# A change to a kernel

A Trainium2 kernel in raw Bass. Each change is traced through the code before it is run; then its result is given, and at the end why.

## The inputs

From the reference program:

~~~python
kernel_name = 'mk_recurrent_d2_jaxref_r8_bc4d9f'
~~~

The reference program's inputs, by name, type and shape:

~~~text
L0_attn_x: float32 [16, 256, 128]
L0_attn_gamma: float32 [128]
L0_attn_w_q: float32 [128, 1024]
L0_attn_w_kv: float32 [128, 2048]
L0_attn_null_kv: float32 [16, 4, 64]
L0_attn_q_scale: float32 [64]
L0_attn_k_scale: float32 [64]
L0_attn_w_out: float32 [1024, 128]
L0_ffn_gate_W: float32 [128, 8]
L0_ffn_gate_b: float32 [8]
L0_ffn_W1: float32 [8, 128, 512]
L0_ffn_b1: float32 [8, 512]
L0_ffn_W2: float32 [8, 512, 128]
L0_ffn_b2: float32 [8, 128]
L1_attn_Wq: float32 [128, 128]
L1_attn_Wk: float32 [128, 128]
L1_attn_Wv: float32 [128, 128]
L1_attn_Wfc: float32 [128, 128]
L1_attn_bfc: float32 [128]
L1_attn_gamma: float32 [128]
L1_attn_beta: float32 [128]
L1_ffn_Wg: float32 [128, 8]
L1_ffn_W1: float32 [8, 128, 512]
L1_ffn_b1: float32 [8, 512]
L1_ffn_W2: float32 [8, 512, 128]
L1_ffn_b2: float32 [8, 128]
~~~

## The kernel

This version passes the check below. Parts that the changes do not touch are left out, as marked.

~~~python
import concourse.bass as bass
from concourse import mybir
from contextlib import ExitStack
F32, I32 = mybir.dt.float32, mybir.dt.int32
ACT, ALU, AX = mybir.ActivationFunctionType, mybir.AluOpType, mybir.AxisListType
NB, N, D = 16, 256, 128
P = 128
T = NB * N
NT = T // P
H, DH = 16, 64
HC = H // 2
NNULL = 2
E, DFF = 8, 512
FC = DFF // P
BLK = 256
# ... lines 16 to 24 left out
RSQRT_MAGIC = float(0x5F3759DF)
NTHR = T // BLK
C_ID, C_TRI, C_NB, C_M1, C_W8, C_RS, C_THR, C_JJ = 0, 128, 256, 320, 576, 584, 840, 856
C_END = C_JJ + (NBLK1 + 1)
GROUPS = [(0, [8 * (g // 2) + g % 2 + 2 * k for k in range(4)]) for g in range(4)] + \
# ... lines 30 to 48 stand in the diff
    ye = nc.dram_tensor("expert_out", (NBLK1 * BLK, D), F32).ap()
    x_v = a["L0_attn_x"].rearrange("b (t p) d -> p (b t) d", p=P)
    out_v = a["out"].rearrange("b (t p) d -> p (b t) d", p=P)
    ctx = ExitStack()
    with ctx:
# ... lines 54 to 57 left out
        bank = [ctx.enter_context(nc.psum_tensor(f"bank{i}", [P, 512], F32)) for i in range(8)]
        RING, SBANK, OBANK, MISC, TRB = bank[0:2], bank[2:4], bank[4:6], bank[6], bank[7]
        const = sb("const", [P, C_END])
        ident, tri = const[:, C_ID:C_ID + P], const[:, C_TRI:C_TRI + P]
# ... lines 62 to 64 left out
        XN = sb("XN", [P, NT, D])
# ... lines 66 to 71 left out
        nkT = small[:, 16:48]
        bfc = small[:, 48:176]
        MV = small[:, 176:240].rearrange("p (n s) -> p n s", s=2)
# ... lines 75 to 82 left out
        at = [0]
        def take(n, rows=P):
            at[0] += n
            assert at[0] <= ARENA, at[0]
            return arena[0:rows, at[0] - n:at[0]]
        raw = take(2 * 4 * 512).rearrange("p (t n) -> p t n", t=2)
        qkn = take(2 * 4 * 512).rearrange("p (t n) -> p t n", t=2)
        sq = take(2 * 512).rearrange("p (i n) -> p i n", i=2)
        qT = take(2 * HC * N).rearrange("p (i c n) -> p i c n", i=2, c=HC)
        kT = take(2 * HC * N).rearrange("p (i c n) -> p i c n", i=2, c=HC)
        Vt = take(2 * 2 * H * DH).rearrange("p (i t n) -> p i t n", i=2, t=2)
# ... lines 94 to 110 stand in the diff
        nm = take(32)
# ... lines 112 to 117 stand in the diff
        attn_end = at[0]
        XN2 = raw_flat = arena[:, 0:NT * D].rearrange("p (t n) -> p t n", t=NT)
        XNT = arena[:, NT * D:2 * NT * D]
        zeros = arena[:, 2 * NT * D:2 * NT * D + 512]
        at[0] = 0
        GA = take(2 * NT * D).rearrange("p (k t n) -> p k t n", k=2, t=NT)
        XN1T = take(NT * D)
        AO = take(NT * D).rearrange("p (t n) -> p t n", t=NT)
# ... lines 126 to 145 left out
        LG0 = arena[:, route0_at:route0_at + 3400]
        S = {n: sem(n) for n in (
# ... lines 148 to 154 stand in the diff
            "ye_full", "ye_evac", "stored0", "stored1", *[f"gathered{q}" for q in range(8)], "silu_done", "x_back", "x1_ready",
            "l1w_in", "qkv1_full", "qk1_evac", "v1_evac", "s1_full", "ttr1_done", "exp1_done", "pt1_full",
            "pt1_evac", "o1_full", "rd1_done", "o1_done", "xa1_in0", "xa1_in1", "ao_ready", "ao_T", "ao_evac",
            "fc_full", "attn1_done", "gate_exp", "out_ready", "out_done", "wexp")}
        class Chain:
            def __init__(self, eng, s):
                self.eng, self.s, self.n = eng, s, 0
            def __call__(self, ins):
# ... lines 163 to 178 stand in the diff
                with eng.Fori(0, n) as i:
                    body(i * 2 + first, first % 2)
                    body(i * 2 + (first + 1), (first + 1) % 2)
            if (last - first + 1) % 2:
                body(last, last % 2)
# ... lines 184 to 192 left out
        def layer_norm(v, link, src, dst, i0, n, done):
            for i in range(i0, i0 + n):
                ins = v.bn_stats(ST6[:, i], src[:, i])
            link(ins)
            for i in range(i0, i0 + n):
                ins = v.bn_aggr(MV[:, i], ST6[:, i])
# ... lines 199 to 202 left out
            for i in range(i0, i0 + n):
                v.tensor_scalar(dst[:, i], src[:, i], MV[:, i, 0:1], RSTD[:, i:i + 1],
                                ALU.subtract, ALU.mult).then_inc(done, 1)
        def route(v, link, layer, mem, M1, M2):
# ... lines 207 to 269 left out
            for k in range(nch):
                M = (M1, M2)[k]
# ... lines 272 to 316 left out
            def step(j, q, more=True):
                p = q % 2
                sp.wait_ge(S["ye_evac"], j + (base + 1))
                dst = ye[bass.ds(j * BLK, BLK), :].rearrange("(t p) d -> p t d", p=P)
                sp.dma_start(dst, yb[:, p].rearrange("p (t d) -> p t d", t=2)).then_inc(S[f"stored{p}"], 16)
                if more:
                    load_block(j + NBUF, q)
# ... lines 324 to 329 left out
        def ffn_tensor(pe, nblk, base, counts):
            XT, HB, YB = bank[0:2], bank[2:6], bank[6:8]
# ... lines 332 to 352 left out
            def step(j, q, i, more=2):
                if more >= 2:
                    turn(j + 2, (q + 2) % NBUF, i + (q + 2) // NBUF)
                if more >= 1:
                    up(j + 1, (q + 1) % NBUF)
                down(j, q)
# ... lines 359 to 367 left out
        def ffn_scalar(act, nblk, base, counts):
            HB = bank[2:6]
# ... lines 370 to 378 left out
        def ffn_vector(v, nblk, base, counts):
            XT, YB = bank[0:2], bank[6:8]
# ... lines 381 to 393 left out
            def step(j, q, i, more=True):
                if more:
                    evac_x(j + 2, q % 2)
                add_b2(j, q, i)
# ... lines 398 to 417 left out
        def _(sp):
# ... lines 419 to 422 left out
            sp.dma_start(gateb, a["L0_ffn_gate_b"].unsqueeze(0).to_broadcast([P, E])).then_inc(S["gate_in"], 16)
            sp.dma_start(gamma0, a["L0_attn_gamma"].unsqueeze(1)).then_inc(S["gate_in"], 16)
            sp.dma_start(gw0, a["L0_ffn_gate_W"]).then_inc(S["gate_in"], 16)
            for h in range(2):
                sp.dma_start(qscale[64 * h:64 * h + 64], a["L0_attn_q_scale"].unsqueeze(1)).then_inc(S["w_in"], 16)
                sp.dma_start(kscale[64 * h:64 * h + 64], a["L0_attn_k_scale"].unsqueeze(1)).then_inc(S["w_in"], 16)
            sp.dma_start(nkp, a["nkp"]).then_inc(S["w_in"], 16)
# ... lines 430 to 436 stand in the diff
                         zeros[:, 0:(512 if (NBLK1 * 2 * D) % 512 == 0 else 256)].unsqueeze(1).to_broadcast(
                             [P, NBLK1 * 2 * D // (512 if (NBLK1 * 2 * D) % 512 == 0 else 256), (512 if (NBLK1 * 2 * D) % 512 == 0 else 256)])).then_inc(S["xe_zero"], 16)
            def load_xa(b, p):
                sp.dma_start(xa[:, p], RA[:, RB(b)]).then_inc(S[f"xa_in{p}"], 16)
            sp.wait_ge(S["tok2_evac"], NT // 4)
# ... lines 442 to 455 stand in the diff
            for w, name in ((wq1, "L1_attn_Wq"), (wk1, "L1_attn_Wk"), (wv1, "L1_attn_Wv"), (wfc, "L1_attn_Wfc")):
                sp.dma_start(w, a[name]).then_inc(S["l1w_in"], 16)
            sp.dma_start(gamma1, a["L1_attn_gamma"].unsqueeze(1)).then_inc(S["l1w_in"], 16)
            sp.dma_start(beta1, a["L1_attn_beta"].unsqueeze(1)).then_inc(S["l1w_in"], 16)
            sp.dma_start(bfc, a["L1_attn_bfc"].unsqueeze(0).to_broadcast([P, D])).then_inc(S["l1w_in"], 16)
# ... lines 461 to 480 left out
        def _(pool):
            pool.memset(zeros, 0.0).then_inc(S["zero_done"], 1)
# ... lines 483 to 525 stand in the diff
            scatter_rows(pool, 1)
# ... lines 527 to 534 left out
        def _(pe):
            def gate_logits(layer, first, gw, XT):
                def logits(g):
                    pe.wait_ge(S["tok_evac"], first + g + 1)
                    for i in range(4 * g, 4 * g + 4):
                        mm = pe.matmul(MISC[:, E * i:E * i + E], XT[:, P * i:P * i + P], gw, start=True, stop=True)
                    return mm
                for g in range(NT // 4):
                    pe.wait_ge(S["xn_ready"], layer * NT + 4 * g + 4)
                    if g >= 2:
                        pe.wait_ge(S["tok_evac"], first + g - 1)
                    for i in range(4):
                        mm = pe.transpose(RING[g % 2][:, P * i:P * i + P], XN[:, 4 * g + i, :], ident)
                    mm.then_inc(S["tok_T"], 1)
                    if layer == 0:
# ... lines 550 to 552 left out
                        for i in range(4):
                            mm = pe.transpose(OBANK[g % 2][:, P * i:P * i + P], XN2[:, 4 * g + i, :], ident)
                        mm.then_inc(S["tok2_T"], 1)
# ... lines 556 to 558 left out
            def ranks(layer, M1, M2):
                pe.wait_ge(S["mask_ready"], (1, 3)[layer])
                for k, M in enumerate((M1, M2)[:1 + layer]):
                    pe.matmul(SBANK[0][:, 256 * k:256 * k + 256], tri, M, start=True, stop=True)
                    mm = pe.matmul(SBANK[1][:, 256 * k:256 * k + 256], ones[:, :], M, start=True, stop=True)
                mm.then_inc(S["rank_full"], 1)
            pe.wait_ge(S["const_in"], 16)
            pe.wait_ge(S["ones_ready"], 1)
# ... lines 567 to 590 stand in the diff
                    r = 64 * (h % 2)
# ... lines 592 to 610 stand in the diff
                pe.wait_ge(S["pt_evac"], b * NG + (g + 1))
# ... lines 612 to 695 stand in the diff
            pe.wait_ge(S["ye_evac"], NBLK0)
# ... lines 697 to 699 left out
            QK, VB, SC, PT, OB = bank[0], bank[1], bank[4], bank[5], bank[6]
            def qkv1(b, p, n):
# ... lines 702 to 704 left out
                for t in range(2):
                    mm = pe.matmul(VB[:, t * D:(t + 1) * D], xa1[:, p, t * P:(t + 1) * P], wv1, start=True, stop=True)
                mm.then_inc(S["qkv1_full"], 1)
# ... lines 708 to 712 left out
            def weigh1(b, p):
                pe.wait_ge(S["exp1_done"], b + 1)
                for k in range(3):
                    mm = pe.transpose(PT[:, P * k:P * k + P], p1b[:, p, P * k:P * k + P], ident)
                mm.then_inc(S["pt1_full"], 1)
                pe.wait_ge(S["pt1_evac"], b + 1)
                for t, k, j in ((0, 0, 0), (1, 1, 0), (1, 2, 1)):
                    mm = pe.matmul(OB[:, t * D:(t + 1) * D], pt1[:, P * k:P * k + P],
# ... lines 721 to 742 left out
            def fc(g):
# ... lines 744 to 746 left out
                for i in range(4):
                    mm = pe.matmul(bank[6 + g % 2][:, P * i:P * i + P], XN1T[:, 512 * g + P * i:512 * g + P * i + P], wfc,
                                   start=True, stop=True)
                mm.then_inc(S["fc_full"], 1)
            pe.wait_ge(S["o1_done"], NB)
            for g in range(NT // 4):
# ... lines 753 to 755 left out
                for i in range(4):
                    mm = pe.transpose(bank[4 + g % 2][:, P * i:P * i + P], AO[:, 4 * g + i, :], ident)
                mm.then_inc(S["ao_T"], 1)
# ... lines 759 to 764 left out
        def _(act):
# ... lines 766 to 774 stand in the diff
                    ins = act.activation(dst, src[:, :], ACT.Copy)
                elif kind == "qk":
                    t, k = n // 4, n % 4
                    s4 = src[:, :].rearrange("p (c n) -> p c n", c=4)
                    if k < 2:
                        ins = act.activation(qT[:, p, 4 * k:4 * k + 4, t * P:(t + 1) * P], s4, ACT.Copy, scale=qscale)
# ... lines 781 to 786 stand in the diff
                t, heads = GROUPS[g]
# ... lines 788 to 794 stand in the diff
            def nm_t(t, h):
                return nm[:, 16 * t + h:16 * t + h + 1]
            def den_t(t, h):
                return den[:, 16 * t + h:16 * t + h + 1]
# ... lines 799 to 829 stand in the diff
                g = GA[:, 0, 4 * q:4 * q + 4, :]
# ... lines 831 to 833 left out
            for g in range(NT // 4):
                act.wait_ge(S["tok_T"], NT // 4 + g + 1)
                act.activation(XN1T[:, 512 * g:512 * g + 512], RING[g % 2][:, :], ACT.Copy).then_inc(S["tok_evac"], 1)
            act.wait_ge(S["gate_exp"], 1)
            act.activation(R1, R2, ACT.Exp).then_inc(S["wexp"], 1)
# ... lines 839 to 867 left out
        def _(v):
            link = Chain(v, S["dve_step"])
            for h in range(2):
                v.wait_ge(S[f"x_in{h}"], 16)
                i0, n = h * NT // 2, NT // 2
                layer_norm(v, link, RS_, XN, i0, n, S["xn_ready"])
                v.wait_ge(S["xn_ready"], i0 + n)
# ... lines 875 to 880 left out
            v.wait_ge(S["w_in"], 16 * 10)
            R = 2 * H
            link(v.tensor_scalar(T1[:, 0:1], qscale, kscale, 8.0, ALU.mult, ALU.mult))
            link(v.tensor_copy(qscale, T1[:, 0:1]))
            link(v.tensor_tensor(LG0[0:R, 3000:3128], nkp, nkp, ALU.mult))
            link(v.tensor_reduce(VE[0:R, 0:1], LG0[0:R, 3000:3128], AX.X, ALU.add))
            link(v.tensor_scalar(VE[0:R, 0:1], VE[0:R, 0:1], 1e-24, None, ALU.max))
# ... lines 888 to 894 stand in the diff
                                 gateb.unsqueeze(1).to_broadcast([P, NT, E]), ALU.add))
            v.wait_ge(S["ones_ready"], 1)
            route(v, link, 0, mem0, M1_0, None)
            def sums(a_, i):
                t, k = UNITS[i]
# ... lines 900 to 923 stand in the diff
                                       op1=ALU.subtract).then_inc(S["sn_step"], 1)
                v.wait_ge(S["sn_step"], b * 2 + 1)
                v.tensor_reduce(nmn, nsn.rearrange("p (h n) -> p h n", n=2), AX.X, ALU.min).then_inc(S["sn_step"], 1)
                v.wait_ge(S["sn_step"], b * 2 + 2)
            def rows_max(b, g):
                t, heads = GROUPS[g]
                n = P * (t + 1)
# ... lines 931 to 937 stand in the diff
                ins.then_inc(S["ttr_done"], 1)
            def null_sub(b, t):
                v.wait_ge(S["ttr_done"], b * NG + (4 if t == 0 else NG))
                v.tensor_tensor(ntmp[:, 32 * t:32 * t + 32].rearrange("p (h n) -> p h n", n=2),
# ... lines 942 to 957 stand in the diff
            def out_norm(b, t):
                v.wait_ge(S["o_full"], b * 2 + (t + 1))
                v.wait_ge(S["rd1_done"], b * 2 + (t + 1))
                for o in range(2):
                    ins = v.tensor_tensor(On[:, 512 * o:512 * o + 512].rearrange("p (h d) -> p h d", d=DH),
                                          OBANK[o][:, :].rearrange("p (h d) -> p h d", d=DH),
                                          rden[:, 16 * t + 8 * o:16 * t + 8 * o + 8].unsqueeze(2).to_broadcast([P, 8, DH]),
                                          ALU.mult)
                ins.then_inc(S["on_done"], 1)
            def y_out(b, t):
# ... lines 968 to 1007 stand in the diff
            xr = RA[:, :].rearrange("p (t d) -> p t d", d=D)
            def combine(q, done):
                s = slice(4 * q, 4 * q + 4)
# ... lines 1011 to 1104 left out
def kernel(**inputs):
    import numpy as np
    import concourse.bacc as _bacc
    from concourse import mybir as _mybir
    from concourse.bass_utils import run_bass_kernel_spmd as _run
# ... lines 1110 to 1120 stand in the diff
        given[f"wp_{l}"] = np.ascontiguousarray(np.concatenate([np.asarray(inputs[f'L{l}_ffn_W1']), w2, b1], axis=2))
        given[f"b2_{l}"] = np.ascontiguousarray(inputs[f'L{l}_ffn_b2'])
    given["const"], given["alibi"] = constants(np)
# ... lines 1124 to 1132 left out
~~~

## The check

Each version is built for the chip and then run in the instruction-level simulator with its race detector on. The run must end, and the outputs must be finite and agree with the reference within bounds. A version can fail by a data race, a semaphore race, a deadlock, NaN or inf, wrong values, a read of memory that it has not written, or a refusal by the build. The simulator fills memory that was never written with NaN and refuses most reads of bytes that still belong to an earlier tile.

## Change 1, to the kernel above

~~~diff
--- before.py
+++ after.py
@@ -30,19 +30,22 @@
          [(1, [4 * (g // 2) + g % 2 + 2 * k for k in range(2)]) for g in range(8)]
 NG = len(GROUPS)
 NU, NQ = 12, 8
-def proj_order(with_next):
-    uses = []
-    for g in range(NG):
-        if with_next and g < NU // 2:
-            uses += [("unit", 2 * g), ("unit", 2 * g + 1)]
-        if g == 6:
-            uses += [("out", 0, 0), ("out", 0, 1)]
-        if with_next and g in QK_SLOTS:
-            uses += [("qk", s) for s in QK_SLOTS[g]]
-    return uses + [("out", 1, 0), ("out", 1, 1)]
-QK_SLOTS = {6: (0, 1), 7: (2, 3), 10: (4, 5), 11: (6, 7)}
-RING_START = NU + NQ
-RING_STEP = len(proj_order(True))
+RING_USES = {
+    0: [("unit", 10, 1)], 2: [("unit", 11, 1)],
+    4: [("qk", 0, 1), ("qk", 1, 1), ("unit", 0, 2)],
+    5: [("qk", 2, 1), ("qk", 3, 1), ("unit", 1, 2)],
+    6: [("qk", 4, 1), ("qk", 5, 1), ("out", 0, 0), ("out", 0, 1)],
+    7: [("qk", 6, 1), ("qk", 7, 1)],
+    8: [("unit", 2, 2)], 9: [("unit", 3, 2)], 10: [("unit", 4, 2)], 11: [("unit", 5, 2)],
+    NG: [("unit", 6, 2), ("unit", 7, 2), ("out", 1, 0), ("out", 1, 1), ("unit", 8, 2), ("unit", 9, 2)]}
+def ring_uses(g, more):
+    return [u for u in RING_USES.get(g, []) if u[0] == "out" or u[2] <= more]
+def ring_order(more):
+    return [u for g in range(NG + 1) for u in ring_uses(g, more)]
+RING_FIRST = [("unit", u, 0) for u in range(8)] + [("qk", s, 0) for s in range(8)] + \
+             [("unit", u, 0) for u in range(8, 12)] + [("unit", u, 1) for u in range(10)]
+RING_START = len(RING_FIRST)
+RING_STEP = len(ring_order(2))
 UNITS = [(0, 0), (0, 1), (0, 2), (0, 3), (1, 0), (1, 1), (1, 2), (1, 3), (0, 4), (0, 5), (1, 4), (1, 5)]
 def block_kernel(nc, a):
     xe = nc.dram_tensor("expert_rows", (NBLK1 * BLK, D), F32).ap()
@@ -94,17 +97,18 @@
         alibi = take(H * N).rearrange("p (h n) -> p h n", h=H)
         wqkv = take(3 * H * DH)
         wo0 = take(HC * D).rearrange("p (c n) -> p c n", c=HC)
-        nvb = take(H * DH, 2 * H)
+        nvT = take(HC * 2 * H).rearrange("p (c n) -> p c n", c=HC)
+        nvw = take(D, 2 * H)
         route0_at = at[0]
-        Sb = take(2 * 512).rearrange("p (i n) -> p i n", i=2)
-        Pb = take(2 * 512).rearrange("p (i n) -> p i n", i=2)
+        Sb = take(3 * 512).rearrange("p (i n) -> p i n", i=3)
+        Pb = take(3 * 512).rearrange("p (i n) -> p i n", i=3)
         PTb = take(2 * 512).rearrange("p (i n) -> p i n", i=2)
         On = take(H * DH)
         OnT = take(H * DH).rearrange("p (c n) -> p c n", c=HC)
         xa = take(2 * N).rearrange("p (i n) -> p i n", i=2)
         ss = take(64).rearrange("p (t n) -> p t n", t=2)
         rn = take(64).rearrange("p (t n) -> p t n", t=2)
-        nw1, nw2, c15 = take(32), take(32), take(32)
+        nw1, nw2, c15 = take(64), take(64), take(64)
         xh = take(64).rearrange("p (t n) -> p t n", t=2)
         nsn = take(64)
         nmn = take(32)
@@ -112,6 +116,7 @@
         den = take(32)
         ntmp = take(64)
         pn = take(64)
+        pns = take(64)
         rden = take(32)
         pnT = take(P, 2 * H)
         nkp = take(P, 2 * H)
@@ -148,7 +153,7 @@
             "const_in", "x_in0", "x_in1", "gate_in", "gate1_in", "w_in", "zero_done", "xe_zero", "ones_ready", "c15_ready", "dve_step",
             "xn_ready", "xn2_ready", "tok_T", "tok_evac", "tok2_T", "tok2_evac", "logits_full", "mask_ready",
             "rank_full", "nk_ready", "nk_full", "nk_evac", "slots_ready", "scattered",
-            "xa_in0", "xa_in1", "ring_full", "ring_evac", "sq_done", "ss_done", "seed_done", "newton", "qn_done",
+            "xa_in0", "xa_in1", "ring_full", "ring_evac", "sq_done", "ss_done", "seed_done", "newton", "qn_done", "seed_step", "pn_scaled",
             "sn_full", "s_full", "scores_seen", "ttr_done", "sn_step", "exp_done", "nsub_done", "pn_done", "den_step", "pt_full",
             "pt_evac", "pnT_full", "pnT_evac", "o_full", "on_done", "y_full", "y_evac",
             *[f"block_in{q}" for q in range(NBUF)], "xT_full", "xT_evac", "h_full", "gelu_done",
@@ -163,16 +168,17 @@
                 ins.then_inc(self.s, 1)
                 self.n += 1
                 self.eng.wait_ge(self.s, self.n)
-        def ring_pos(with_next):
-            return {u: i for i, u in enumerate(proj_order(with_next))}
-        def ring_use(b, use, with_next=True):
+        def ring_use(b, use, more=2):
             if isinstance(b, int) and b == -1:
-                return use[1] if use[0] == "unit" else NU + use[1]
-            return RING_START + b * RING_STEP + ring_pos(with_next)[use]
-        def ring_bank(use, with_next=True, start=False):
+                return RING_FIRST.index(use)
+            base = b * RING_STEP + RING_START
+            if more == 0:
+                base = RING_START + (NB - 2) * RING_STEP + len(ring_order(1))
+            return base + ring_order(more).index(use)
+        def ring_bank(use, more=2, start=False):
             if start:
-                return (use[1] if use[0] == "unit" else NU + use[1]) % 2
-            return (RING_START + ring_pos(with_next)[use]) % 2
+                return RING_FIRST.index(use) % 2
+            return ring_use(0, use, more) % 2
         def pairs(eng, first, last, body):
             n = (last - first + 1) // 2
             if n > 0:
@@ -430,7 +436,7 @@
             sp.dma_start(wqkv[:, 0:H * DH], a["L0_attn_w_q"]).then_inc(S["w_in"], 16)
             sp.dma_start(wqkv[:, H * DH:3 * H * DH], a["L0_attn_w_kv"]).then_inc(S["w_in"], 16)
             sp.dma_start(alibi, a["alibi"]).then_inc(S["w_in"], 16)
-            sp.dma_start(nvb, a["nvb"]).then_inc(S["w_in"], 16)
+            sp.dma_start(nvT, a["nvT"]).then_inc(S["w_in"], 16)
             sp.dma_start(wo0, a["L0_attn_w_out"].rearrange("(c p) n -> p c n", p=P)).then_inc(S["w_in"], 16)
             sp.wait_ge(S["zero_done"], 1)
             sp.dma_start(xe.rearrange("(p r) d -> p (r d)", p=P).rearrange("p (r c) -> p r c", c=512 if (NBLK1 * 2 * D) % 512 == 0 else 256),
@@ -442,14 +448,11 @@
             load_xa(0, 0)
             load_xa(1, 1)
             def attn_step(b, p):
-                sp.wait_ge(S["ring_evac"], ring_use(b, ("unit", NU - 1)) + 1)
+                sp.wait_ge(S["ring_evac"], ring_use(b, ("unit", NU - 1, 1)) + 1)
                 load_xa(b + 3, 1 - p)
-            sp.wait_ge(S["ring_evac"], NU)
+            sp.wait_ge(S["ring_evac"], ring_use(-1, ("unit", NU - 1, 0)) + 1)
             load_xa(2, 0)
-            m = (NB - 3) // 2
-            pairs(sp, 0, 2 * m - 1, attn_step)
-            for b in range(2 * m, NB - 3):
-                attn_step(b, b % 2)
+            pairs(sp, 0, NB - 4, attn_step)
             sp.wait_ge(S["y_evac"], 2 * NB)
             sp.wait_ge(S["scattered"], 16 * NT)
             sp.dma_start(RA[:, :].rearrange("p (t d) -> p t d", d=D), x_v).then_inc(S["x_back"], 16)
@@ -483,43 +486,40 @@
             pool.memset(ones[:, :], 1.0).then_inc(S["ones_ready"], 1)
             pool.memset(c15, 1.5).then_inc(S["c15_ready"], 1)
             pool.wait_ge(S["c15_ready"], 1)
-            def square(a_, i, p_use, first):
-                t, k = UNITS[i]
-                pool.wait_ge(S["ring_evac"], p_use + 1)
-                if i >= 2:
-                    pool.wait_ge(S["ss_done"], a_ * NQ + (i - 1))
-                r = raw[:, t, 512 * k:512 * k + 512]
-                pool.tensor_tensor(sq[:, i % 2], r, r, ALU.mult).then_inc(S["sq_done"], 1)
-            def unit_len(a_, t):
-                pool.wait_ge(S["seed_done"], a_ * 2 + (t + 1))
-                y, n = rn[:, t], 0
+            def squares(a_, use):
+                for i in range(NQ):
+                    t, k = UNITS[i]
+                    pool.wait_ge(S["ring_evac"], use(i) + 1)
+                    if i >= 2:
+                        pool.wait_ge(S["ss_done"], a_ * NQ + (i - 1))
+                    r = raw[:, t, 512 * k:512 * k + 512]
+                    pool.tensor_tensor(sq[:, i % 2], r, r, ALU.mult).then_inc(S["sq_done"], 1)
+            def normalise(a_):
+                pool.wait_ge(S["seed_done"], a_ + 1)
+                y, n = rn[:, :, :].rearrange("p t n -> p (t n)"), 0
+                x = xh[:, :, :].rearrange("p t n -> p (t n)")
                 for _ in range(3):
-                    for out, i0, i1, op in ((nw1, y, y, ALU.mult), (nw2, nw1, xh[:, t], ALU.mult),
+                    for out, i0, i1, op in ((nw1, y, y, ALU.mult), (nw2, nw1, x, ALU.mult),
                                             (nw1, nw2, c15, ALU.add), (y, y, nw1, ALU.mult)):
                         pool.tensor_tensor(out, i0, i1, op).then_inc(S["newton"], 1)
                         n += 1
-                        pool.wait_ge(S["newton"], a_ * 24 + (12 * t + n))
-            def normalise(a_, t):
-                for k in range(4):
-                    pool.tensor_tensor(qkn[:, t, 512 * k:512 * k + 512].rearrange("p (h d) -> p h d", d=DH),
-                                       raw[:, t, 512 * k:512 * k + 512].rearrange("p (h d) -> p h d", d=DH),
-                                       rn[:, t, 8 * k:8 * k + 8].unsqueeze(2).to_broadcast([P, 8, DH]),
-                                       ALU.mult).then_inc(S["qn_done"], 1)
-            def lengths(a_, use):
-                for i in range(6):
-                    square(a_, i, use(i), False)
-                unit_len(a_, 0)
-                normalise(a_, 0)
-                for i in range(6, 8):
-                    square(a_, i, use(i), False)
-                unit_len(a_, 1)
-                normalise(a_, 1)
-            lengths(0, lambda i: ring_use(-1, ("unit", i)))
+                        pool.wait_ge(S["newton"], a_ * 12 + n)
+                for t in range(2):
+                    for k in range(4):
+                        pool.tensor_tensor(qkn[:, t, 512 * k:512 * k + 512].rearrange("p (h d) -> p h d", d=DH),
+                                           raw[:, t, 512 * k:512 * k + 512].rearrange("p (h d) -> p h d", d=DH),
+                                           rn[:, t, 8 * k:8 * k + 8].unsqueeze(2).to_broadcast([P, 8, DH]),
+                                           ALU.mult).then_inc(S["qn_done"], 1)
+            squares(0, lambda i: ring_use(-1, ("unit", i, 0)))
+            normalise(0)
+            squares(1, lambda i: ring_use(-1, ("unit", i, 1)))
+            def step(b, p):
+                normalise(b + 1)
+                squares(b + 2, lambda i: ring_use(b, ("unit", i, 2)))
+            pairs(pool, 0, NB - 3, step)
+            normalise(NB - 1)
             pool.wait_ge(S["xe_zero"], 16)
             scatter_rows(pool, 0)
-            def step(b, p):
-                lengths(b + 1, lambda i: ring_use(b, ("unit", i)))
-            pairs(pool, 0, NB - 2, step)
             for p in range(2):
                 pool.wait_ge(S[f"stored{p}"], 16 * stores(0)[p])
             gather_rows(pool, 0)
@@ -567,24 +567,33 @@
             pe.wait_ge(S["gate_in"], 48)
             gate_logits(0, 0, gw0, XNT)
             pe.wait_ge(S["nk_ready"], 1)
-            pe.transpose(TRB[:, 0:2 * H], nkp, ident[0:2 * H, 0:2 * H]).then_inc(S["nk_full"], 1)
+            pe.transpose(TRB[:, 0:2 * H], nkp, ident[0:2 * H, 0:2 * H])
+            for c in range(HC):
+                mm = pe.matmul(TRB[0:2 * H, P:2 * P], nvT[:, c], wo0[:, c], start=(c == 0), stop=(c == HC - 1))
+            mm.then_inc(S["nk_full"], 1)
             ranks(0, M1_0, None)
             pe.wait_ge(S["tok2_evac"], NT // 4)
-            def unit(a_, p, u, use, b_):
-                t, k = UNITS[u]
-                if not (isinstance(b_, int) and b_ == -1 and u < 2):
-                    pe.wait_ge(S["ring_evac"], ring_use(b_, ("unit", u)) - 1)
-                pe.matmul(RING[use][:, :], xa[:, p, t * P:(t + 1) * P], wqkv[:, 512 * k:512 * k + 512],
-                          start=True, stop=True).then_inc(S["ring_full"], 1)
-            def turn_qk(a_, s, use, b_):
-                t, k = s // 4, s % 4
-                pe.wait_ge(S["ring_evac"], ring_use(b_, ("qk", s)) - 1)
-                pe.wait_ge(S["qn_done"], a_ * NQ + (s + 1))
-                for c in range(4):
-                    mm = pe.transpose(RING[use][:, P * c:P * c + P], qkn[:, t, 512 * k + P * c:512 * k + P * c + P],
-                                      ident)
+            def ring_in(use, bnk, b, p, more=2):
+                n = ring_use(b, use, more)
+                if not isinstance(n, int) or n >= 2:
+                    pe.wait_ge(S["ring_evac"], n - 1)
+                if use[0] == "unit":
+                    t, k = UNITS[use[1]]
+                    mm = pe.matmul(RING[bnk][:, :], xa[:, p, t * P:(t + 1) * P], wqkv[:, 512 * k:512 * k + 512],
+                                   start=True, stop=True)
+                elif use[0] == "qk":
+                    t, k = use[1] // 4, use[1] % 4
+                    pe.wait_ge(S["qn_done"], (b + use[2] if b != -1 else 0) * NQ + (use[1] + 1))
+                    for c in range(4):
+                        mm = pe.transpose(RING[bnk][:, P * c:P * c + P], qkn[:, t, 512 * k + P * c:512 * k + P * c + P],
+                                          ident)
+                else:
+                    pe.wait_ge(S["on_done"], b * 2 + (use[1] + 1))
+                    for c in range(4):
+                        mm = pe.transpose(RING[bnk][:, P * c:P * c + P],
+                                          On[:, 512 * use[2] + P * c:512 * use[2] + P * c + P], ident)
                 mm.then_inc(S["ring_full"], 1)
-            def scores(b, p, g):
+            def scores(p, g):
                 t, heads = GROUPS[g]
                 n = P * (t + 1)
                 for k, h in enumerate(heads):
@@ -592,19 +601,16 @@
                     mm = pe.matmul(SBANK[g % 2][:, n * k:n * k + n], qT[r:r + 64, p, h // 2, t * P:(t + 1) * P],
                                    kT[r:r + 64, p, h // 2, 0:n], start=True, stop=True)
                 mm.then_inc(S["s_full"], 1)
-            def head_start(b, p, b_, with_next_prev=True):
-                pe.wait_ge(S["ring_evac"], ring_use(b_, ("qk", NQ - 1)) + 1)
+            def null_scores(p):
                 for t in range(2):
                     for c in range(HC):
                         mm = pe.matmul(MISC[:, 32 * t + 4 * c:32 * t + 4 * c + 4], qT[:, p, c, t * P:(t + 1) * P],
                                        nkT[:, 4 * c:4 * c + 4], start=True, stop=True)
                 mm.then_inc(S["sn_full"], 1)
-                scores(b, p, 0)
-                scores(b, p, 1)
             def turn_p(b, g):
                 pe.wait_ge(S["exp_done"], b * NG + (g + 1))
                 for k in range(4):
-                    mm = pe.transpose(TRB[:, P * k:P * k + P], Pb[:, g % 2, P * k:P * k + P], ident)
+                    mm = pe.transpose(TRB[:, P * k:P * k + P], Pb[:, g % 3, P * k:P * k + P], ident)
                 mm.then_inc(S["pt_full"], 1)
             def weigh(b, p, g):
                 t, heads = GROUPS[g]
@@ -612,84 +618,73 @@
                 for k, h in enumerate(heads):
                     for j in range(t + 1):
                         o = OBANK[h // 8][:, DH * (h % 8):DH * (h % 8) + DH]
-                        pe.matmul(o, PTb[:, g % 2, P * ((t + 1) * k + j):P * ((t + 1) * k + j) + P],
-                                  Vt[:, p, j, DH * h:DH * h + DH], start=(h % 8 == 0 and j == 0), stop=False,
-                                  skip_group_check=True)
+                        mm = pe.matmul(o, PTb[:, g % 2, P * ((t + 1) * k + j):P * ((t + 1) * k + j) + P],
+                                       Vt[:, p, j, DH * h:DH * h + DH], start=(h % 8 == 0 and j == 0), stop=(j == t),
+                                       skip_group_check=True)
+                if g in (3, NG - 1):
+                    mm.then_inc(S["o_full"], 1)
             def turn_null(b, t):
-                pe.wait_ge(S["pn_done"], b * 2 + (t + 1))
-                pe.transpose(MISC[0:2 * H, 0:P], pn[:, 32 * t:32 * t + 32], ident).then_inc(S["pnT_full"], 1)
-            def weigh_null(b, t):
+                pe.wait_ge(S["pn_scaled"], b * 2 + (t + 1))
+                pe.transpose(MISC[0:2 * H, 0:P], pns[:, 32 * t:32 * t + 32], ident).then_inc(S["pnT_full"], 1)
+            def project(b, t, more):
                 pe.wait_ge(S["pnT_evac"], b * 2 + (t + 1))
-                for o in range(2):
-                    mm = pe.matmul(OBANK[o][:, :], pnT, nvb[:, 512 * o:512 * o + 512], start=False, stop=True,
-                                   skip_group_check=True)
-                mm.then_inc(S["o_full"], 1)
-            def turn_o(b, t, wn):
-                pe.wait_ge(S["on_done"], b * 2 + (t + 1))
-                for o in range(2):
-                    pe.wait_ge(S["ring_evac"], ring_use(b, ("out", t, o), wn) - 1)
-                    for c in range(4):
-                        mm = pe.transpose(RING[ring_bank(("out", t, o), wn)][:, P * c:P * c + P],
-                                          On[:, 512 * o + P * c:512 * o + P * c + P], ident)
-                    mm.then_inc(S["ring_full"], 1)
-            def project(b, t, wn):
-                pe.wait_ge(S["ring_evac"], ring_use(b, ("out", t, 1), wn) + 1)
+                pe.matmul(MISC[:, 0:D], pnT, nvw, start=True, stop=False)
+                pe.wait_ge(S["ring_evac"], ring_use(b, ("out", t, 1), more) + 1)
                 for c in range(HC):
-                    mm = pe.matmul(MISC[:, 0:D], OnT[:, c], wo0[:, c], start=(c == 0), stop=(c == HC - 1))
+                    mm = pe.matmul(MISC[:, 0:D], OnT[:, c], wo0[:, c], start=False, stop=(c == HC - 1))
                 mm.then_inc(S["y_full"], 1)
-            def step(b, p, wn=True):
+            def step(b, p, i, more=2):
+                def ring(g):
+                    for use in ring_uses(g, more):
+                        if use == ("unit", 0, 2):
+                            pe.wait_ge(S[f"xa_in{p}"], (i + 2) * 16)
+                        ring_in(use, ring_bank(use, more), b, (p + use[2]) % 2, more)
                 for g in range(NG):
-                    if g + 2 < NG:
+                    if g == NG - 3 and more:
+                        pe.wait_ge(S["ring_evac"], ring_use(b, ("qk", NQ - 1, 1), more) + 1)
+                        pe.wait_ge(S["y_evac"], b * 2 + 1)
+                        null_scores(1 - p)
+                    if g + 2 < NG or more:
                         pe.wait_ge(S["ttr_done"], b * NG + (g + 1))
-                        scores(b, p, g + 2)
-                    if wn and g < NU // 2:
-                        for u in (2 * g, 2 * g + 1):
-                            if u == 0:
-                                pe.wait_ge(S[f"xa_in{1 - p}"], xa_count(p))
-                            unit(b + 1, 1 - p, u, ring_bank(("unit", u)), b)
-                    if g == 4:
+                        if g + 2 < NG:
+                            scores(p, g + 2)
+                        else:
+                            scores(1 - p, g + 2 - NG)
+                    if g == 6:
                         turn_null(b, 0)
+                    ring(g)
+                    if g == 7:
+                        project(b, 0, more)
                     if g == 5:
                         pe.wait_ge(S["on_done"], b * 2 + 1)
+                    if g == 1:
+                        if not isinstance(b, int) or b > 0:
+                            pe.wait_ge(S["on_done"], b * 2)
                     if g:
                         weigh(b, p, g - 1)
-                    if g == 4:
-                        weigh_null(b, 0)
-                    if g == 6:
-                        turn_o(b, 0, wn)
-                    if g == 7:
-                        pe.wait_ge(S["sn_full"], b + 1)
-                        project(b, 0, wn)
-                    if wn and g in QK_SLOTS:
-                        for s in QK_SLOTS[g]:
-                            turn_qk(b + 1, s, ring_bank(("qk", s)), b)
                     turn_p(b, g)
+                weigh(b, p, NG - 1)
+                ring(NG)
                 turn_null(b, 1)
-                weigh(b, p, NG - 1)
-                weigh_null(b, 1)
-                if wn:
-                    head_start(b + 1, 1 - p, b)
-                    pe.wait_ge(S["sn_step"], (b + 1) * 2 + 1)
-                turn_o(b, 1, wn)
-                project(b, 1, wn)
-            xa_loop = {}
-            def xa_count(p):
-                return xa_loop["i"] * 16 + (16 if p == 0 else 32)
+                project(b, 1, more)
             pe.wait_ge(S["w_in"], 16 * 10)
-            pe.wait_ge(S["xa_in0"], 16)
-            for u in range(NU):
-                unit(0, 0, u, ring_bank(("unit", u), start=True), -1)
-            for s in range(NQ):
-                turn_qk(0, s, ring_bank(("qk", s), start=True), -1)
-            pe.wait_ge(S["nk_evac"], 1)
-            head_start(0, 0, -1)
-            with pe.Fori(0, (NB - 2) // 2) as i:
-                xa_loop["i"] = i
-                step(i * 2, 0)
-                step(i * 2 + 1, 1)
+            for use in RING_FIRST:
+                if use == ("unit", 0, use[2]):
+                    pe.wait_ge(S[f"xa_in{use[2]}"], 16)
+                if use == ("unit", 8, 0):
+                    pe.wait_ge(S["nk_evac"], 1)
+                    pe.wait_ge(S["ring_evac"], ring_use(-1, ("qk", NQ - 1, 0)) + 1)
+                    null_scores(0)
+                    scores(0, 0)
+                    scores(0, 1)
+                ring_in(use, ring_bank(use, start=True), -1, use[2])
+            step(0, 0, 0)
+            step(1, 1, 0)
+            with pe.Fori(0, (NB - 4) // 2) as i:
+                step(i * 2 + 2, 0, i + 1)
+                step(i * 2 + 3, 1, i + 1)
             for b in range(NB - 2, NB):
-                xa_loop["i"] = b // 2
-                step(b, b % 2, wn=b + 1 < NB)
+                step(b, b % 2, b // 2, more=NB - 1 - b)
             pe.wait_ge(S["y_evac"], 2 * NB)
             ffn_tensor(pe, NBLK0, 0, loads0)
             pe.wait_ge(S["gate1_in"], 16)
@@ -766,9 +761,10 @@
             for g in range(NT // 4):
                 act.wait_ge(S["tok_T"], g + 1)
                 act.activation(XNT[:, 512 * g:512 * g + 512], RING[g % 2][:, :], ACT.Copy).then_inc(S["tok_evac"], 1)
-            def ring_out(kind, n, use, bnk, a_=None, p=None):
-                act.wait_ge(S["ring_full"], use + 1)
+            def ring_out(use, n_use, bnk, p):
+                act.wait_ge(S["ring_full"], n_use + 1)
                 src = RING[bnk]
+                kind, n = use[0], use[1]
                 if kind == "unit":
                     t, k = UNITS[n]
                     dst = raw[:, t, 512 * k:512 * k + 512] if k < 4 else Vt[:, p, t, 512 * (k - 4):512 * (k - 3)]
@@ -781,6 +777,7 @@
                     else:
                         ins = act.activation(kT[:, p, 4 * (k - 2):4 * (k - 2) + 4, t * P:(t + 1) * P], s4, ACT.Copy)
                 else:
+                    n = use[2]
                     ins = act.activation(OnT[:, 4 * n:4 * n + 4], src[:, :].rearrange("p (c n) -> p c n", c=4), ACT.Copy)
                 ins.then_inc(S["ring_evac"], 1)
             def probs(b, g):
@@ -788,7 +785,7 @@
                 n = P * (t + 1)
                 act.wait_ge(S["ttr_done"], b * NG + (g + 1))
                 for k, h in enumerate(heads):
-                    ins = act.activation(Pb[:, g % 2, n * k:n * k + n], Sb[:, g % 2, n * k:n * k + n], ACT.Exp,
+                    ins = act.activation(Pb[:, g % 3, n * k:n * k + n], Sb[:, g % 3, n * k:n * k + n], ACT.Exp,
                                          bias=nm_t(t, h), scale=-1.0,
                                          accum_out=den_t(t, h))
                 ins.then_inc(S["exp_done"], 1)
@@ -799,31 +796,25 @@
             def null_probs(b, t):
                 act.wait_ge(S["nsub_done"], b * 2 + (t + 1))
                 act.activation(pn[:, 32 * t:32 * t + 32], ntmp[:, 32 * t:32 * t + 32], ACT.Exp).then_inc(S["pn_done"], 1)
-            def step(b, p, wn=True):
+            def step(b, p, more=2):
+                def ring(g):
+                    for use in ring_uses(g, more):
+                        ring_out(use, ring_use(b, use, more), ring_bank(use, more), (p + use[2]) % 2)
                 for g in range(NG):
                     probs(b, g)
-                    if wn and g < NU // 2:
-                        for u in (2 * g, 2 * g + 1):
-                            ring_out("unit", u, ring_use(b, ("unit", u)), ring_bank(("unit", u)), p=1 - p)
                     if g == 3:
                         null_probs(b, 0)
-                    if g == 6:
-                        for o in range(2):
-                            ring_out("out", o, ring_use(b, ("out", 0, o), wn), ring_bank(("out", 0, o), wn))
-                    if wn and g in QK_SLOTS:
-                        for s in QK_SLOTS[g]:
-                            ring_out("qk", s, ring_use(b, ("qk", s)), ring_bank(("qk", s)), p=1 - p)
-                null_probs(b, 1)
-                for o in range(2):
-                    ring_out("out", o, ring_use(b, ("out", 1, o), wn), ring_bank(("out", 1, o), wn))
-            for u in range(NU):
-                ring_out("unit", u, ring_use(-1, ("unit", u)), ring_bank(("unit", u), start=True), p=0)
-            act.wait_ge(S["nk_ready"], 1)
-            for s in range(NQ):
-                ring_out("qk", s, ring_use(-1, ("qk", s)), ring_bank(("qk", s), start=True), p=0)
+                    if g == NG - 2:
+                        null_probs(b, 1)
+                    ring(g)
+                ring(NG)
+            for use in RING_FIRST:
+                if use == ("qk", 0, 0):
+                    act.wait_ge(S["nk_ready"], 1)
+                ring_out(use, ring_use(-1, use), ring_bank(use, start=True), use[2])
             pairs(act, 0, NB - 3, step)
-            step(NB - 2, 0)
-            step(NB - 1, 1, wn=False)
+            for b in range(NB - 2, NB):
+                step(b, b % 2, more=NB - 1 - b)
             ffn_scalar(act, NBLK0, 0, loads0)
             def silu(q):
                 act.wait_ge(S[f"gathered{q}"], 16 * 4)
@@ -888,7 +879,8 @@
             rsqrt(v, link, RSTD[0:R, 0:1], VE[0:R, 0:1], T1[0:R, 0:1], T2[0:R, 0:1])
             v.tensor_scalar(nkp, nkp, RSTD[0:R, 0:1], None, ALU.mult).then_inc(S["nk_ready"], 1)
             v.wait_ge(S["nk_full"], 1)
-            v.tensor_copy(nkT, TRB[:, 0:R]).then_inc(S["nk_evac"], 1)
+            v.tensor_copy(nkT, TRB[:, 0:R])
+            v.tensor_copy(nvw, TRB[0:R, P:2 * P]).then_inc(S["nk_evac"], 1)
             v.wait_ge(S["logits_full"], 1)
             link(v.tensor_tensor(mem0[0].rearrange("p (t e) -> p t e", e=E),
                                  MISC[:, 0:256].rearrange("p (t e) -> p t e", e=E),
@@ -900,24 +892,17 @@
                 v.wait_ge(S["sq_done"], a_ * NQ + (i + 1))
                 v.tensor_reduce(ss[:, t, 8 * k:8 * k + 8], sq[:, i % 2].rearrange("p (h d) -> p h d", d=DH),
                                 AX.X, ALU.add).then_inc(S["ss_done"], 1)
-                if k == 3:
-                    v.wait_ge(S["ss_done"], a_ * NQ + (i + 1))
-                    v.tensor_scalar(ss[:, t], ss[:, t], 1e-24, None, ALU.max).then_inc(S["den_step"], 1)
-                    v.wait_ge(S["den_step"], seed_count(a_, t, 0))
-                    v.tensor_scalar(xh[:, t], ss[:, t], -0.5, None, ALU.mult)
-                    v.tensor_scalar(rn[:, t].bitcast(I32), ss[:, t].bitcast(I32), 1, None, ALU.logical_shift_right)\
-                     .then_inc(S["den_step"], 1)
-                    v.wait_ge(S["den_step"], seed_count(a_, t, 1))
-                    v.tensor_scalar(rn[:, t].bitcast(I32), rn[:, t].bitcast(I32), -1.0, RSQRT_MAGIC,
-                                    ALU.mult, ALU.add).then_inc(S["seed_done"], 1)
-            DEN_STEP = 8
-            def seed_count(a_, t, k):
-                if isinstance(a_, int) and a_ == 0:
-                    return 2 * t + k + 1
-                return (a_ - 1) * DEN_STEP + (4 + 2 * t + k + 1)
-            def den_count(b, t, k, wn):
-                base = 4 + 4 if wn else 4
-                return b * DEN_STEP + (base + 2 * t + k + 1)
+            def seeds(a_):
+                x, y, half = (m[:, :, :].rearrange("p t n -> p (t n)") for m in (ss, rn, xh))
+                v.wait_ge(S["ss_done"], (a_ + 1) * NQ)
+                v.tensor_scalar(x, x, 1e-24, None, ALU.max).then_inc(S["seed_step"], 1)
+                v.wait_ge(S["seed_step"], a_ * 2 + 1)
+                v.tensor_scalar(half, x, -0.5, None, ALU.mult)
+                v.tensor_scalar(y.bitcast(I32), x.bitcast(I32), 1, None, ALU.logical_shift_right)\
+                 .then_inc(S["seed_step"], 1)
+                v.wait_ge(S["seed_step"], a_ * 2 + 2)
+                v.tensor_scalar(y.bitcast(I32), y.bitcast(I32), -1.0, RSQRT_MAGIC,
+                                ALU.mult, ALU.add).then_inc(S["seed_done"], 1)
             def null_scores(b):
                 v.wait_ge(S["sn_full"], b + 1)
                 v.scalar_tensor_tensor(out=nsn, in0=MISC[:, 0:64], scalar=-1.0, in1=nbias, op0=ALU.mult,
@@ -931,7 +916,7 @@
                 v.wait_ge(S["s_full"], b * NG + (g + 1))
                 v.sem_inc(S["scores_seen"], 1)
                 for k, h in enumerate(heads):
-                    ins = v.tensor_tensor_reduce(out=Sb[:, g % 2, n * k:n * k + n], in0=SBANK[g % 2][:, n * k:n * k + n],
+                    ins = v.tensor_tensor_reduce(out=Sb[:, g % 3, n * k:n * k + n], in0=SBANK[g % 2][:, n * k:n * k + n],
                                                  in1=alibi[:, h, N - n:N], scale=-1.0,
                                                  scalar=nmn[:, 16 * t + h:16 * t + h + 1], op0=ALU.add, op1=ALU.min,
                                                  accum_out=nm[:, 16 * t + h:16 * t + h + 1])
@@ -942,16 +927,20 @@
                                 nm[:, 16 * t:16 * t + 16].unsqueeze(2).to_broadcast([P, H, 2]),
                                 nsn[:, 32 * t:32 * t + 32].rearrange("p (h n) -> p h n", n=2),
                                 ALU.subtract).then_inc(S["nsub_done"], 1)
-            def denominators(b, t, wn):
+            def denominators(b, t):
                 v.wait_ge(S["pn_done"], b * 2 + (t + 1))
                 d = rden[:, 16 * t:16 * t + 16]
                 v.tensor_reduce(d, pn[:, 32 * t:32 * t + 32].rearrange("p (h n) -> p h n", n=2), AX.X, ALU.add)\
                  .then_inc(S["den_step"], 1)
-                v.wait_ge(S["den_step"], den_count(b, t, 0, wn))
+                v.wait_ge(S["den_step"], b * 4 + (2 * t + 1))
                 v.wait_ge(S["exp_done"], b * NG + (4 if t == 0 else NG))
                 v.tensor_tensor(d, d, den[:, 16 * t:16 * t + 16], ALU.add).then_inc(S["den_step"], 1)
-                v.wait_ge(S["den_step"], den_count(b, t, 1, wn))
+                v.wait_ge(S["den_step"], b * 4 + (2 * t + 2))
                 v.reciprocal(d, d).then_inc(S["rd1_done"], 1)
+                v.wait_ge(S["rd1_done"], b * 2 + (t + 1))
+                v.tensor_tensor(pns[:, 32 * t:32 * t + 32].rearrange("p (h n) -> p h n", n=2),
+                                pn[:, 32 * t:32 * t + 32].rearrange("p (h n) -> p h n", n=2),
+                                d.unsqueeze(2).to_broadcast([P, H, 2]), ALU.mult).then_inc(S["pn_scaled"], 1)
             def null_turned(b, t):
                 v.wait_ge(S["pnT_full"], b * 2 + (t + 1))
                 v.tensor_copy(pnT, MISC[0:2 * H, 0:P]).then_inc(S["pnT_evac"], 1)
@@ -968,40 +957,50 @@
                 v.wait_ge(S["y_full"], b * 2 + (t + 1))
                 v.tensor_copy(RS_[:, bass.ds(b * 2 + t, 1), :].rearrange("p t d -> p (t d)"), MISC[:, 0:D])\
                  .then_inc(S["y_evac"], 1)
-            def step(b, p, wn=True):
+            def step(b, p, more=2):
                 for g in range(NG):
-                    if g + 1 < NG:
-                        rows_max(b, g + 1)
+                    if g == 5:
+                        denominators(b, 0)
+                        out_norm(b, 0)
+                    if g == 8:
+                        y_out(b, 0)
+                    if g + 2 < NG:
+                        rows_max(b, g + 2)
+                    elif more:
+                        if g + 2 == NG:
+                            null_scores(b + 1)
+                        rows_max(b + 1, g + 2 - NG)
                     if g == 2:
                         null_sub(b, 0)
-                    if g == NG - 2:
+                    if g == NG - 3:
                         null_sub(b, 1)
-                    if wn and 1 <= g <= 4:
-                        sums(b + 1, 2 * g - 2)
-                        sums(b + 1, 2 * g - 1)
-                    if g == 5:
-                        denominators(b, 0, wn)
-                        out_norm(b, 0)
+                    if g == 6:
+                        null_turned(b, 0)
+                    if more == 2 and g in SUMS:
+                        sums(b + 2, SUMS[g])
                     v.wait_ge(S["pt_full"], b * NG + (g + 1))
                     v.tensor_copy(PTb[:, g % 2, :], TRB[:, :]).then_inc(S["pt_evac"], 1)
-                    if g == 3:
-                        null_turned(b, 0)
-                    if g == 8:
-                        y_out(b, 0)
+                denominators(b, 1)
+                out_norm(b, 1)
+                if more == 2:
+                    for i in range(len(SUMS), NQ):
+                        sums(b + 2, i)
+                    seeds(b + 2)
                 null_turned(b, 1)
-                denominators(b, 1, wn)
-                out_norm(b, 1)
-                if wn:
-                    null_scores(b + 1)
-                    rows_max(b + 1, 0)
                 y_out(b, 1)
+            SUMS = {6: 0, 7: 1, 10: 2, 11: 3}
             for i in range(NQ):
                 sums(0, i)
+            seeds(0)
             null_scores(0)
             rows_max(0, 0)
+            rows_max(0, 1)
+            for i in range(NQ):
+                sums(1, i)
+            seeds(1)
             pairs(v, 0, NB - 3, step)
-            step(NB - 2, 0)
-            step(NB - 1, 1, wn=False)
+            for b in range(NB - 2, NB):
+                step(b, b % 2, more=NB - 1 - b)
             ffn_vector(v, NBLK0, 0, loads0)
             v.wait_ge(S["y_evac"], 2 * NB)
             v.wait_ge(S["x_back"], 16)
@@ -1110,11 +1109,12 @@
     given = {n: np.ascontiguousarray(inputs[n]) for n in _INS}
     nkv = np.asarray(inputs['L0_attn_null_kv']).reshape(H, NNULL, 2, DH)
     nkp = np.zeros((2 * H, P), np.float32)
-    nvb = np.zeros((2 * H, H * DH), np.float32)
+    nvT = np.zeros((P, HC, 2 * H), np.float32)
     for h in range(H):
-        nkp[2 * h:2 * h + 2, DH * (h % 2):DH * (h % 2) + DH] = nkv[h, :, 0]
-        nvb[2 * h:2 * h + 2, DH * h:DH * h + DH] = nkv[h, :, 1]
-    given["nkp"], given["nvb"] = nkp, nvb
+        half = slice(DH * (h % 2), DH * (h % 2) + DH)
+        nkp[2 * h:2 * h + 2, half] = nkv[h, :, 0]
+        nvT[half, h // 2, 2 * h:2 * h + 2] = nkv[h, :, 1].T
+    given["nkp"], given["nvT"] = nkp, nvT
     for l in range(2):
         w2 = np.asarray(inputs[f'L{l}_ffn_W2']).reshape(E, FC, P, D).transpose(0, 2, 1, 3).reshape(E, P, DFF)
         b1 = np.asarray(inputs[f'L{l}_ffn_b1']).reshape(E, FC, P).transpose(0, 2, 1)
~~~

### Trace

1. The hunks in order.
   - Schedule: `RING_USES`, `RING_FIRST` and `ring_order` replace `proj_order`.
   - Arena: `nvb` gives way to `nvT` and `nvw`. `Sb` and `Pb` become three deep. `nw1`, `nw2` and `c15` grow to 64, and `pns` is new.
   - Semaphores: `seed_step` and `pn_scaled` are new. `ring_use` and `ring_bank` are rewritten.
   - SP: loads `nvT`, with new `ring_evac` thresholds for the `xa` slots.
   - Pool: `squares` and `normalise` are split and run two blocks ahead, and `scatter_rows(pool, 0)` moves after the loop.
   - PE: a product into `TRB[0:32,128:256]`, `ring_in`, early `null_scores` and `scores`, null term moved from OBANK to MISC.
   - ACT: `ring` and the `g % 3` slots.
   - DVE: `seeds`, `denominators` and a new order in `step`.
   - Host: builds `nvT`.

2. Ring counts. `RING_FIRST` has 8+8+4+10 = 30 uses. `ring_order(2)` has 1+1+3+3+4+2+4+6 = 24. `ring_order(1)` has 14 and `ring_order(0)` has 4. Block 0 starts at 30, block 13 at 342, block 14 at 366 and block 15 at 380. The `more == 0` base is 30+14*24+14 = 380, which agrees. Both 30 and 24 are even, so the Python-time `ring_bank` matches every Fori trip. Use n waits for `ring_evac` n-1, hence use n-2 has left the bank. ACT walks the same list.

3. `xa` slots. SP loads blocks 0 and 1, waits for unit 11 of block 0 (position 19, value 20), then loads block 2. `attn_step(b)` waits for `("unit", 11, 1)` and loads b+3 into slot 1-p, whose last reader is that unit. `pairs(sp, 0, 12)` reaches block 15. On PE, b=0 waits for 32 on `xa_in0` and b=2 has i=1 and waits for 48. The last, b=13, has i=6 and waits for 128, the eighth load of slot 1. All match.

4. Could `raw` be overwritten while Pool reads it? Unit 0 of b+2 comes after qk 0 and 1 of b+1, which wait for `qn_done`, so `raw[:,0]` parts 0 and 1 are free for units 0 and 1. Units 2 to 7 come after all eight qk uses. `qkn` is rewritten by `normalise(b+1)` after `squares(b+1)`, which waited for unit 7, behind qk of block b. `seeds(b+2)` waits for `ss_done` of (b+3)*8, which implies unit 7 and therefore all `qn_done` of b+1, so `rn` and `xh` are free. `sq` reuse for i=0 and 1 is covered by the intervening `seed_done` wait.

5. `Vt`: units 8 and 9 of b+2 write slot p only after `weigh(b, p, NG-1)`. The Trainium skill's TensorE page says matmuls start and complete in program order, so their `ring_full` covers the reads. Units 10 and 11 of b+1 go to the other slot at g=0 and 2, whose readers ended with block b-1.

6. Three-deep `Sb` and `Pb`. At DVE step g, `rows_max(g+2)` writes slot (g-1)%3, and `pt_full` of g-1 was already waited for, hence `exp_done` too. `probs(g)` writes `Pb[g%3]`, last read by `turn_p(g-3)`. It waits for `ttr_done` of g, issued at DVE step g-2, after `pt_full` of g-3. Twelve divides by three, so the block edge keeps the pattern. `SBANK[g%2]` waits for `ttr_done` of g.

7. MISC, with the PE `sn_step` wait removed. Is anything left to order the null-score read against later writes? `null_scores(1-p)` writes at g=9 after `y_evac` b*2+1. DVE reads at g=10. The next PE write, `turn_null(b, 1)`, waits for `pn_scaled` b*2+2, which DVE issues after that read and its `sn_step` waits. `project` waits for `pnT_evac`. `turn_null(b, 0)` waits for `pn_scaled`, behind `y_out(b-1, 1)`. Closed both ways.

8. OBANK. Heads 0 and 8 come first in their banks in both t passes and carry `start=True`. The Trainium skill's PSUM page says the start clears bits and later matmuls overwrite where a bit is clear. Each head's columns thus start fresh and j=1 adds. `weigh(b, p, 4)` waits for `on_done` b*2+1 at g=5, and `weigh(b, p, 0)` waits for b*2. `on_done` follows both DVE reads.

9. Null term: `nvT[:, c]` [128,32] against `wo0[:, c]` gives [32,128], and `pns` is `pn` times the reciprocal, so the sum equals the old projection. `w_in` still counts ten DMAs. DVE waits for 160 before `nk_ready`, so PE reads landed `nvT` and `wo0`. The start in TRB clears bits, not the transposed key data. `nvw` is written before `nk_evac`, which PE awaits before unit 8.

10. Startup: `scores(0, 0)` overwrites SBANK, which held ranks. It waits for qk 7, which depends on `seeds(0)`, behind `route` on DVE. The LG0 scratch of 3400 words now covers `Sb`, `Pb` and part of `PTb`, all first written after `route`; `nkp` lies beyond it.

11. Deadlock hunt in a middle block. PE g=5 waits for `on_done`; DVE g=5 needs `o_full` from `weigh` 3 at PE g=4 and `pn_done` from ACT g=3. PE g=6 needs `pn_scaled` from DVE g=5. PE g=7 needs `pnT_evac` from DVE g=6. DVE g=8 needs `y_full` from PE g=7. DVE sums 0 to 3 at g=6, 7, 10 and 11 need units from g=4, 5, 8 and 9. At the end DVE finishes `out_norm` before sums 4 to 7, so PE's `out` uses can pass, then `turn_null`. No cycle appears. Blocks 14 and 15 skip matching work on PE, ACT and DVE; Pool ends with `normalise(15)`.

12. Other state: `nsn` and `nmn` are rewritten at g=10, after `rows_max` 11 and `null_sub(b, 1)` at g=9. `nm` for t=0 was read by `probs` 0 to 3, ordered by `pt_full`. `On` and `OnT` reuse lies behind `y_full` or PE order. `zeros` shares words with `sq[0]`; the first write by `squares(0)` keeps its place. The late scatter is still before `gather_rows`, and SP waits for `scattered`.

13. Open points: what is taken from the arena grows by 544 words (2176 bytes) and `ARENA` is left out, so it cannot be held against that limit. `b != -1` in `ring_in` meets a Fori expression; ordinary inequality gives the correct first branch. The expected result is a pass. The riskiest new access is the early null score in MISC, closed by `pe.wait_ge(S["pn_scaled"], b * 2 + (t + 1))`.

Verdict before the run: it passes the check (chance of passing: 82 in 100).

### Result

The version was refused by the build.

~~~text
ValueError: Cannot take boolean of RuntimeValue at compile time! Try & or | instead
  line 684, in _: step(i * 2 + 2, 0, i + 1)
  line 655, in step: ring(g)
  line 641, in ring: ring_in(use, ring_bank(use, more), b, (p + use[2]) % 2, more)
  line 586, in ring_in: pe.wait_ge(S["qn_done"], (b + use[2] if b != -1 else 0) * NQ + (use[1] + 1))
~~~

## Trying a fix

The message says that a `RuntimeValue` was used as a truth value while the kernel was being built. Its innermost line, 586, is the `qn_done` wait in `ring_in`, where the change put `b + use[2] if b != -1 else 0`. Line 684 calls `step(i * 2 + 2, 0, i + 1)` inside `pe.Fori`, so `b` is an expression, `b != -1` is another one, and Python's conditional cannot choose by it. Step 13 named the comparison but wrongly took it for ordinary inequality. Blocks -1, 0 and 1 pass plain integers, so they built. The repair here settles the case in Python: any non-integer `b` takes `b + use[2]`, and only the integer -1 takes 0. `ring_use` and the g == 1 wait in `step` already test `isinstance` first; no other printed comparison of `b` lacks it.

~~~diff
--- before.py
+++ after.py
@@ -584,5 +584,5 @@
                 elif use[0] == "qk":
                     t, k = use[1] // 4, use[1] % 4
-                    pe.wait_ge(S["qn_done"], (b + use[2] if b != -1 else 0) * NQ + (use[1] + 1))
+                    pe.wait_ge(S["qn_done"], (b + use[2] if not isinstance(b, int) or b != -1 else 0) * NQ + (use[1] + 1))
                     for c in range(4):
                         mm = pe.transpose(RING[bnk][:, P * c:P * c + P], qkn[:, t, 512 * k + P * c:512 * k + P * c + P],
~~~

For an expression `b`, `not isinstance(b, int)` ends the test before the comparison, and the wait becomes `(b + 1) * NQ + (use[1] + 1)`. Integer blocks keep their counts, and the start keeps 1 to 8. The patch adds no instruction and no space. What remains is whatever the early refusal hid: the rest of PE's code, the code of ACT and DVE, and then the races and the deadlocks that the trace weighed without a run. Those orders recount as closed. Chance of passing: 83 in 100.

The patched version failed with a data race.

~~~text
RaceCondition: Single-core race (core 0)
WRITE(arena) without proper synchronization with prior op READ(arena) which is DVE instruction #419, but this WRITE is only synchronized with DVE instructions through #418.
Prior Instruction I-6205 : DVE TensorTensor wait:S[ttr_done]>=R[DVE_tmp_6198] out=[dt.float32@arena_set+37312:[[39000, 128], [1, 32]]] in=[dt.float32@arena_set+37232:[[39000, 128], [1, 16], [0, 2]], dt.float32@arena_set+37152:[[39000, 128], [1, 32]]] op=AluOpType.subtract  update:S[nsub_done]++1
[cut]
~~~

### A second try, on top of the first

The first cause was right: the build now finishes, and a race that the refusal hid shows. The printed instruction is the earlier reader, DVE #419. Its starts 37152 (`nsn`), 37232 (`nm`) and 37312 (`ntmp`) differ by 80 and 160, which fits t = 1: `null_sub(b, 1)`. The writer is cut off. By program order it is `scalar_tensor_tensor` into `nsn` in `null_scores(b + 1)`. `null_sub` waits for `ttr_done`, which covers DVE through #418 only. Formerly `denominators(b, 1)` waited for `pn_done`, behind `nsub_done`, before `nsn` was rewritten. The change puts the subtraction at g = 9 and the rewrite at g = 10, before that wait. The repair needs `nsub_done` at b * 2 + 2 just before the rewrite. Other reuse of `nmn`, `nm`, `ss` and `rden` lies behind existing waits.

~~~diff
--- before.py
+++ after.py
@@ -969,4 +969,5 @@
                     elif more:
                         if g + 2 == NG:
+                            v.wait_ge(S["nsub_done"], b * 2 + 2)
                             null_scores(b + 1)
                         rows_max(b + 1, g + 2 - NG)
~~~

The wait counts both subtractions of block b, so the next block's `nsn` write is ordered after the last read of the old values. It cannot close a cycle: DVE issued `null_sub(b, 1)` one group earlier, and that waits only for `ttr_done` of groups already reduced. Later increments come from DVE after the wait. The remaining risk is the cut writer being another one, or a further reuse in the reordered blocks or the late scatter. Chance of passing: 80 in 100.

The patched version passed the check.

The pass confirms both edits together: the build ends and no race is left on the checked run. It does not single out the cut writer, and the patched version was not run on a chip. The patch cures the fault for the check and keeps the early scores. The first try wrote of the orders in the trace that they "recount as closed"; that was wrong for the rewrite of `nsn`, which no wait ordered after the t = 1 subtraction. No printed line shows another place to mend.

## Why change 1 failed

The rule that decides the first fault is the message's: a `RuntimeValue`, here an expression built from a `Fori` index, has no truth value at build time. Before the change the block number was a separate argument, `a_`, and the wait was plain arithmetic, `a_ * NQ + (s + 1)`, with no branch.

The rule for the second fault is the race detector's: a write on the Vector engine needs, after that engine's earlier read of the same words, a chain of waits or an explicit drain, and issue order on the Vector engine is neither.

On a chip. The build refuses this version, so no program exists and nothing reaches a chip.

The trace in hindsight. Step 13 quoted the deciding expression and assumed, without checking, that a `Fori` expression compares to a Python boolean. The guards in `ring_use` and `ring_in` were the hint that it does not.

Step 12 is also too quick: it closes the rewrite of `nsn` at g=10 with "after `null_sub(b, 1)` at g=9", which is only issue order on the Vector engine. The second run reported a race whose earlier read fits that subtraction, and the patched version, with a wait on `nsub_done` between the two, passed.

Step 1 is inexact on Pool: in block b it runs `normalise(b + 1)` and `squares(b + 2)`, so only `squares` is two blocks ahead.

The ring counts 30, 24, 14 and 4, the starts 366 and 380, the `xa` thresholds and the 544 words recount correctly.

To carry over. When a helper once called with Python integers is also called inside a `Fori` body, check each place where Python takes the truth value of an expression in the loop-derived argument, such as an `if` or a conditional expression: it needs a cure such as an `isinstance` guard that short-circuits first, a separate Python argument such as `more`, or plain arithmetic without a branch. When a rewrite moves ahead of a wait, look for what else orders it after the last read, on the same engine too.
